# A change to a kernel

A Trainium2 kernel in raw Bass. Each change is traced through the code before it is run; then its result is given, and at the end why.

## The inputs

From the reference program:

~~~python
kernel_name = 'mk_adj_ffn_d1_adj_r2_003ea9'
~~~

The reference program's inputs, by name, type and shape:

~~~text
x: float32 [128, 128, 128]
adj: float32 [128, 128, 128]
L0_gnn_epsilon: float32 []
L0_gnn_W1: float32 [128, 512]
L0_gnn_b1: float32 [512]
L0_gnn_rms_weight: float32 [512]
L0_gnn_W2: float32 [512, 128]
L0_gnn_b2: float32 [128]
L0_ffn_ln1_w: float32 [128]
L0_ffn_ln2_w: float32 [128]
L0_ffn_wq: float32 [128, 128]
L0_ffn_wk: float32 [64, 128]
L0_ffn_wv: float32 [64, 128]
L0_ffn_wo: float32 [128, 128]
L0_ffn_router_w: float32 [8, 128]
L0_ffn_w1: float32 [8, 341, 128]
L0_ffn_w2: float32 [8, 128, 341]
L0_ffn_w3: float32 [8, 341, 128]
~~~

## The kernel

This version passes the check below. Parts that the changes do not touch are left out, as marked.

~~~python
import numpy as np
import concourse.bass as bass
from concourse import mybir
from contextlib import ExitStack
F32 = mybir.dt.float32
BF16 = mybir.dt.bfloat16
I32, U32 = mybir.dt.int32, mybir.dt.uint32
ALU = mybir.AluOpType
ACT = mybir.ActivationFunctionType
X_AXIS = mybir.AxisListType.X
BATCHES, TOKENS, DIM = 128, 128, 128
PER_GROUP = 4
GROUPS = BATCHES // PER_GROUP
COLS = PER_GROUP * TOKENS
GNN_HID = 512
GNN_CHUNKS = GNN_HID // 128
HEADS, KV_HEADS, HEAD_DIM = 4, 2, 32
EXPERTS = 8
HID = 341
# ... lines 20 to 23 left out
CHOICES = 2
LISTS = CHOICES * EXPERTS
# ... lines 26 to 30 left out
SORTED_ROWS = PAD_ROW + UNUSED * 128
DUMPS = LISTS + UNUSED
ROW_GATES, ROW_TOKEN, ROW = DIM, DIM + CHOICES, DIM + 4
UNROLL = 8
TURNS = TILES_PER_CHOICE // UNROLL
def gnn_attention_moe(nc, t):
    ctx = ExitStack()
    with ctx:
        def sb(name, shape, dt=F32):
            return ctx.enter_context(nc.sbuf_tensor(name, shape, dt))
# ... lines 41 to 44 left out
        ident = sb("ident_sb", [128, 128])
# ... lines 46 to 61 left out
        w2g = sb("w2g", [128, GNN_CHUNKS, DIM])
# ... lines 63 to 79 left out
        wr = sb("wr", [128, EXPERTS])
# ... lines 81 to 83 left out
        minus_half = sb("minus_half", [128, 8])
        ln_eps = sb("ln_eps", [128, PER_GROUP])
# ... lines 86 to 88 left out
        group_tokens = sb("group_tokens", [128, PER_GROUP])
# ... lines 90 to 102 left out
        rrms_cols = sb("rrms_cols", [128, COLS])
        hid = sb("hid", [128, GNN_CHUNKS, COLS])
        stats2 = sb("stats2", [128, PER_GROUP, 6])
        carry = sb("carry", [128, 1])
        mv2 = sb("mv2", [128, PER_GROUP, 2])
        var2 = sb("var2", [128, 2, PER_GROUP])
        rstd2 = sb("rstd2", [128, 2, PER_GROUP])
        ln2 = sb("ln2", [128, PER_GROUP, DIM])
        hn = sb("hn", [128, PER_GROUP, DIM])
        hnT = sb("hnT", [128, COLS])
        rope = sb("rope", [128, 4, COLS])
        qT = sb("qT", [128, COLS])
        kT = sb("kT", [128, COLS])
        v = sb("v", [128, PER_GROUP, KV_HEADS, HEAD_DIM])
        neg_max = sb("neg_max", [128, HEADS, PER_GROUP])
# ... lines 118 to 125 stand in the diff
        ss2 = sb("ss2", [128, PER_GROUP])
        ms2 = sb("ms2", [128, PER_GROUP])
        rrms2 = sb("rrms2", [128, PER_GROUP])
        flat = sb("flat", [128, PER_GROUP, DIM])
        rows = sb("rows", [128, PER_GROUP, ROW])
        flT = sb("flT", [128, COLS])
        logits = sb("logits", [128, PER_GROUP, EXPERTS])
        sorted8 = sb("sorted8", [128, PER_GROUP, EXPERTS])
        order8 = sb("order8", [128, PER_GROUP, EXPERTS], U32)
        order2 = sb("order2", [128, PER_GROUP, CHOICES])
        chosen = sb("chosen", [128, PER_GROUP, CHOICES, EXPERTS], BF16)
# ... lines 137 to 139 left out
        list_end = sb("list_end", [128, LISTS])
        rank = sb("rank", [128, PER_GROUP, LISTS])
        slot_f = sb("slot_f", [128, PER_GROUP, CHOICES])
        slot = sb("slot", [128, PER_GROUP, CHOICES], I32)
        ends_i = sb("ends_i", [1, LISTS], I32)
        count_f = sb("count_f", [1, LISTS])
        tiles_f = sb("tiles_f", [1, LISTS])
        first_tile = sb("first_tile", [1, CHOICES, EXPERTS + 1])
# ... lines 148 to 153 left out
        past_counts = past_row[:, 0:LISTS * FULL_TILES].rearrange("p (l n) -> p l n", l=LISTS)
        past = past_row[:, 0:TILES_PER_CHOICE * EXPERTS].rearrange("p (n e) -> p n e", e=EXPERTS)
        past_tiles = rope[0:1, :, :].rearrange("p h n -> p (h n)")[:, 0:TILES_PER_CHOICE * EXPERTS].rearrange(
            "p (n e) -> p n e", e=EXPERTS)
        tile_row = sb("tile_row", [1, CHOICES * TILES_PER_CHOICE], I32)
        tile_expert = sb("tile_expert", [1, CHOICES * TILES_PER_CHOICE], I32)
        zero_rows = sb("zero_rows", [128, DIM])
# ... lines 161 to 168 stand in the diff
        pa = [bank(f"pa{i}") for i in range(3)]
        pb = [bank(f"pb{i}") for i in range(5)]
        sems = {}
        def S(name):
            if name not in sems:
                sems[name] = sem(name)
            return sems[name]
        STAGED = [(mask_rows[:], hid[:, 0, :]), (ident_bf[:], ident[:]), (before_bf[:], hid[:, 1, 0:128]),
                  (ones_bf[:], ones[:])]
        CONSTS = [(ident[:], "ident"), (hid[:, 0:2, :], "narrow"), (cos[:], "cos"), (sin[:], "sin"), (index8[:], "index8"),
                  (list_base[:], "list_base"), (tile_no[:], "tile_no"), (tile_first[:], "tile_first"), (pad_tail[:], "pad_tail"),
                  (rows[:, :, ROW_TOKEN:ROW], "first_tokens")]
        WEIGHTS = [(w1g[:], "w1g"), (w1gT[:], "w1gT"), (b1g[:], "b1g"), (rmsw[:], "rmsw"), (w2g[:], "w2g"),
                   (b2g[:], "b2g"), (eps_col[:], "eps"), (norm1[:], "norm1"), (norm2[:], "norm2"), (wq[:], "wq"),
                   (wk2[:], "wk"), (wv[:], "wv"), (wo[:], "wo"), (wr[:], "wr")]
        EXPERT_WEIGHTS = [(w1e[:], "w1e"), (w3e[:], "w3e"), (w2e[:], "w2e")]
        consts_in, weights_in, experts_in = sem("consts_in"), sem("weights_in"), sem("experts_in")
        scattered = [[sem(f"scattered{n}{k}") for k in range(CHOICES)] for n in range(PER_GROUP)]
        tile_loaded = [sem(f"tile_loaded{u}") for u in range(UNROLL)]
        added = [sem(f"added{u}") for u in range(UNROLL)]
        init_stored = [sem(f"init_stored{u}") for u in range(2)]
        block = ctx.enter_context(nc.Block())
        def pipelined(eng, steps):
            lag = {"Z": 1, "A": 0, "B": -1, "C": -2, "D": -3}
            def turn(i, fixed):
                for stages, step in steps:
                    groups = {s: i + lag[s.upper()] for s in stages}
                    if fixed:
                        groups = {s: g if 0 <= g < GROUPS else None for s, g in groups.items()}
                    missing = [s for s, g in groups.items() if g is None]
                    if len(missing) < len(groups) and not any(s.isupper() for s in missing):
                        step(*groups.values())
            for i in range(-1, 4):
                turn(i, True)
            with eng.Fori(4, GROUPS - 1) as i:
                turn(i, False)
            for i in range(GROUPS - 1, GROUPS + 3):
                turn(i, True)
# ... lines 207 to 219 left out
        def since(n, first):
            return not isinstance(n, int) or n >= first
        def x1_of(g, lo=0, hi=COLS):
            return xs[:, bass.ds(g, 1), lo:hi].rearrange("p g n -> p (g n)")
        def pad_rows(eng, first_row, n, tails, padded):
            body = t["sorted"][bass.ds(first_row, 128 * n)].rearrange("(n p) c -> p n c", p=128)
            eng.dma_start(body[:, :, 0:DIM], zero_rows[:].unsqueeze(1).to_broadcast([128, n, DIM])).then_inc(padded, 16)
# ... lines 227 to 231 left out
        def _(sp):
# ... lines 233 to 242 left out
            def store_sums(c):
                sp.wait_ge(S("xs_done"), c + 1)
                sp.dma_start(t["out"][bass.ds(c * COLS, COLS)].rearrange("(b n) c -> n b c", b=PER_GROUP),
                             x1_of(c).rearrange("p (b c) -> p b c", b=PER_GROUP)).then_inc(S("sums_stored"), 16)
# ... lines 247 to 250 left out
            sp.dma_start(t["out"][ALL_TOKENS:ALL_TOKENS + 128 * DUMPS].rearrange("(n p) c -> p n c", p=128),
                         zero_rows[:].unsqueeze(1).to_broadcast([128, DUMPS, DIM])).then_inc(S("sums_stored"), 16)
# ... lines 253 to 264 left out
            for n in range(PER_GROUP):
                for k in range(CHOICES):
                    sp.wait_ge(scattered[n][k], 16 * GROUPS)
            sp.wait_ge(S("tables_done"), CHOICES)
            def second_pads():
                sp.wait_ge(S("padded_2"), 32 * EXPERTS)
            def load_tile(n, u):
                row = sp.value_load(tile_row[0:1, bass.ds(n, 1)], min_val=0, max_val=SORTED_ROWS - 128)
                if since(n, UNROLL):
                    sp.wait_ge(S("scaled"), n - UNROLL + 1)
                    sp.wait_ge(S("token_done"), n - UNROLL + 1)
                sp.dma_start(tile_in[:, u, :], t["sorted"][bass.ds(row, 128)]).then_inc(tile_loaded[u], 16)
            tiles(sp, load_tile, second_pads)
        @block.gpsimd
        def _(pool):
# ... lines 280 to 285 left out
            pool.memset(group_tokens[:], float(COLS))
# ... lines 287 to 290 left out
            def rstd_1(z):
                pool.wait_ge(S("mv1_done"), z + 1)
                pool.tensor_tensor(var1[:], mv1[:, :, 1], ln_eps[:], ALU.add).then_inc(S("var1_done"), 1)
                pool.wait_ge(S("var1_done"), z + 1)
                pool.wait_ge(S("ln1_done"), z)
                pool.tensor_tensor(rstd1[:], var1[:], minus_half[:, 0:4], ALU.pow).then_inc(S("rstd1_done"), 1)
            def add_b2(a):
                pool.wait_ge(S("ln1_done"), a + 1)
                x1 = x1_of(a).rearrange("p (b c) -> p b c", b=PER_GROUP)
                pool.tensor_tensor(x1, x1, b2g[:].unsqueeze(1).to_broadcast([128, PER_GROUP, DIM]),
                                   ALU.add).then_inc(S("b2_done"), 1)
            def rrms_1(a):
# ... lines 303 to 308 stand in the diff
                pool.tensor_scalar(var2[:, 1, :], mv2[:, :, 1], 1.0 + RMS_EPS, RMS_EPS * LN_EPS, ALU.mult,
# ... lines 310 to 317 stand in the diff
                pool.wait_ge(S("ms2_scaled"), c + 1)
                pool.tensor_tensor(ms2[:], ms2[:], rms_eps[:], ALU.add).then_inc(S("ms2_done"), 1)
                pool.wait_ge(S("ms2_done"), c + 1)
                pool.wait_ge(S("flat_done"), c)
                pool.tensor_tensor(rrms2[:], ms2[:], minus_half[:, 0:4], ALU.pow).then_inc(S("rrms2_done"), 1)
            def hold(before):
                pool.wait_ge(S("held_done"), before)
                pool.tensor_tensor(held[:], ln_eps[:, 0:1], rms_eps[:, 0:1], ALU.add).then_inc(S("held_done"), 1)
            def scatter(d):
                pool.wait_ge(S("slot_done"), d + 1)
                pool.wait_ge(S("gates_done"), d + 1)
                pool.wait_ge(S("flat_copied"), d + 1)
                hold(d)
                for n in range(PER_GROUP):
# ... lines 332 to 345 stand in the diff
            pool.wait_ge(S("sums_stored"), 16 * GROUPS + 16)
            def add_tile(n, u):
                pool.wait_ge(S("scaled"), n + 1)
                pool.wait_ge(S("token_done"), n + 1)
                hold(GROUPS + n)
                pool.indirect_dma_start(t["out"][:], bass.IndirectOffsetOnAxis(ap=token[:, u:u + 1], axis=0),
                                        expert_out[:, u, :], None, compute_op=ALU.add).then_inc(added[u], 16)
            def all_added():
                for u in range(UNROLL):
                    pool.wait_ge(added[u], 16 * TURNS)
            tiles(pool, add_tile, all_added)
            for u in range(UNROLL):
                pool.wait_ge(added[u], 32 * TURNS)
        @block.scalar
        def _(act):
# ... lines 361 to 363 left out
            def agg_out(a):
                act.wait_ge(S("agg_psum"), a + 1)
                act.wait_ge(S("hid_psum"), 4 * a)
                act.copy(agg[:], pa[2][:]).then_inc(S("agg_done"), 1)
            def diags(a):
# ... lines 369 to 373 left out
            def rrms_out(a):
                act.wait_ge(S("rrms_psum"), a + 1)
                act.wait_ge(S("scaled_done"), 4 * a)
                act.copy(rrms_cols[:], pa[2][:]).then_inc(S("rrms_cols_done"), 1)
            def silus(a):
                for c in range(GNN_CHUNKS):
                    act.wait_ge(S("scaled_done"), 4 * a + c + 1)
                    act.activation(hid[:, c, :], hid[:, c, :], ACT.Silu, scale=rmsw[:, c:c + 1]
                                   ).then_inc(S("silu_done"), 1)
            def hnT_out(b):
                act.wait_ge(S("hnT_psum"), b + 1)
                act.wait_ge(S("v_psum"), b)
                act.copy(hnT[:], pb[0][:]).then_inc(S("hnT_done"), 1)
            def v_out(b):
                act.wait_ge(S("v_psum"), b + 1)
                act.wait_ge(S("y_psum"), b)
                act.copy(v[:], pb[0][:, 0:256].rearrange("p (b g d) -> p b g d", b=4, g=2)).then_inc(S("v_done"), 1)
            def exps(b):
                for h in range(HEADS):
                    act.wait_ge(S("max_done"), 4 * b + h + 1)
                    act.wait_ge(S("pT_psum"), 4 * b)
                    act.wait_ge(S("rsum_done"), b)
                    for n in range(PER_GROUP):
                        last = act.activation(probs[:, h, n * 128:(n + 1) * 128], pb[1 + h][:, n * 128:(n + 1) * 128],
# ... lines 398 to 407 stand in the diff
                for n in range(PER_GROUP):
                    act.wait_ge(S("ss2_done"), 4 * c + n)
                    act.activation(x2_sq[:], x2[:, n, :], ACT.Square, accum_out=ss2[:, n:n + 1]
                                   ).then_inc(S("ss2_done"), 1)
# ... lines 412 to 417 stand in the diff
            def flat_copy(d):
# ... lines 419 to 439 stand in the diff
            def columns(n, u):
                act.wait_ge(S("tokT_psum"), n + 1)
                if since(n, 2):
                    act.wait_ge(S("u_psum"), n - 1)
                act.copy(tokT[:, u % 2, :], pa[0][:, 0:128]).then_inc(S("tokT_done"), 1)
            def hidden_columns(n, u):
                act.wait_ge(S("hhT_psum"), n + 1)
                if since(n, 2):
                    act.wait_ge(S("e_psum"), n - 1)
                for c, (lo, m) in enumerate(HID_CHUNKS):
                    if c != 1:
                        parts = slice(0, 2) if c == 0 else slice(2, 3)
                        last = act.copy(hhT[0:m, u % 2, parts, :],
                                        pa[1][0:m, 128 * parts.start:128 * parts.stop].rearrange(
                                            "p (c n) -> p c n", n=128))
                last.then_inc(S("hhT_done"), 1)
            def expert(n, u):
# ... lines 457 to 459 left out
                act.activation(act_g[:, u % 2, :], pb[u % 2][:, 0:HID], ACT.Silu).then_inc(S("g_done"), 1)
# ... lines 461 to 468 left out
        def _(dve):
# ... lines 470 to 472 left out
            half = HEAD_DIM // 2
# ... lines 474 to 481 left out
            dve.tensor_scalar(eps_ident[:], ident[:], eps_col[:, 0:1], None, ALU.mult).then_inc(S("prep"), 1)
# ... lines 483 to 486 left out
            dve.tensor_copy(wq_rot[:, :, half:], wq[:, :, 0:half]).then_inc(S("prep"), 1)
            dve.wait_ge(S("prep"), 2)
            dve.tensor_scalar(wk_rot[:, :, 0:half], wk[:, :, half:], -1.0, None, ALU.mult)
            dve.tensor_copy(wk_rot[:, :, half:], wk[:, :, 0:half]).then_inc(S("prep"), 1)
# ... lines 491 to 493 left out
            dve.tensor_reduce(ms_base[:], pa[2][:, 0:4], X_AXIS, ALU.add).then_inc(S("prep"), 1)
            dve.wait_ge(S("prep"), 4)
            dve.tensor_scalar(ms_least[:], ms_base[:], -1.0 / GNN_HID, None, ALU.mult)
            dve.tensor_scalar(ms_base[:], ms_base[:], 1.0 / GNN_HID, RMS_EPS, ALU.mult, ALU.add).then_inc(S("prep"), 1)
            def per_batch(ap):
                return ap.unsqueeze(1).to_broadcast([128, PER_GROUP, 128])
            def stats_1(z):
# ... lines 501 to 508 left out
                dve.tensor_tensor(adj_eps[:], adj_in[:], per_batch(eps_ident[:]), ALU.add).then_inc(S("adj_ready"), 1)
# ... lines 510 to 512 left out
            def norm_1(z):
                dve.wait_ge(S("rstd1_done"), z + 1)
                for n in range(PER_GROUP):
                    last = dve.tensor_scalar(ln1[:, n, :], x1_of(z, n * DIM, (n + 1) * DIM), mv1[:, n, 0:1], rstd1[:, n:n + 1],
                                             ALU.subtract, ALU.mult)
                last.then_inc(S("ln1_done"), 1)
            def gram_product(a):
                dve.wait_ge(S("gram_agg_psum"), a + 1)
                dve.wait_ge(S("ms_psum"), a)
                dve.scalar_tensor_tensor(agg_gram[:], pa[0][:], gram_b[:, 0:1], agg[:], ALU.add, ALU.mult
                                         ).then_inc(S("gram_product_done"), 1)
            def ms_out(a):
                dve.wait_ge(S("ms_psum"), a + 1)
                dve.tensor_scalar(ms[:], pa[2][:, 0:4], ms_least[:, 0:1], ms_base[:, 0:1], ALU.max, ALU.add
                                  ).then_inc(S("ms_done"), 1)
            def scale_hid(a, lo, hi):
                dve.wait_ge(S("rrms_cols_done"), a + 1)
# ... lines 530 to 536 stand in the diff
                scale_hid(a, 0, 2)
# ... lines 538 to 552 stand in the diff
                dve.tensor_copy(carry[:], stats2[:, 0, 0:1])
                for n in range(PER_GROUP):
                    last = dve.bn_aggr(mv2[:, n, :], stats2[:, n, :])
                last.then_inc(S("mv2_done"), 1)
            def x2_out(c):
                dve.wait_ge(S("wo_psum"), c + 1)
                dve.wait_ge(S("flat_done"), c)
                dve.tensor_tensor(x2[:].rearrange("p b c -> p (b c)"), pb[3][:], ln2[:].rearrange("p b c -> p (b c)"),
                                  ALU.add).then_inc(S("x2_done"), 1)
            def sums_out(c):
                dve.wait_ge(S("x2_done"), c + 1)
# ... lines 564 to 575 stand in the diff
                last.then_inc(S("ln2_done"), 1)
            def ropes(b):
                for n in range(4):
                    dve.wait_ge(S("qk_psum"), 4 * b + n + 1)
                    dve.tensor_tensor(rope[:, n, :].rearrange("p (b t) -> p b t", b=4),
                                      pb[1 + n][:].rearrange("p (b t) -> p b t", b=4), per_batch((cos, sin)[n % 2][:]),
                                      ALU.mult).then_inc(S("rope_done"), 1)
                    if n % 2:
                        dve.wait_ge(S("rope_done"), 4 * b + n + 1)
                        dve.wait_ge(S("s_psum"), 2 * b)
                        dve.tensor_tensor((kT, qT)[n // 2][:], rope[:, n - 1, :], rope[:, n, :], ALU.add
                                          ).then_inc(S("qk_done"), 1)
            def maxes(b):
                for h in range(HEADS):
                    dve.wait_ge(S("s_psum"), 2 * b + 1 + h // 2)
                    dve.wait_ge(S("probs_done"), 4 * b)
                    dve.tensor_reduce(neg_max[:, h, :], pb[1 + h][:].rearrange("p (b s) -> p b s", b=4), X_AXIS,
                                      ALU.max, negate=True).then_inc(S("max_done"), 1)
# ... lines 594 to 629 stand in the diff
                                             order2[:, :, k:k + 1].to_broadcast([128, PER_GROUP, EXPERTS]),
                                             ALU.is_equal)
                last.then_inc(S("chosen_done"), 1)
            def gates(d):
                dve.wait_ge(S("numer_done"), d + 1)
                dve.tensor_reduce(gate_sums[:, 0, :], numer8[:], X_AXIS, ALU.add)
                dve.tensor_tensor(gate_sums[:, 1, :], numer8[:, :, 0], numer8[:, :, 1], ALU.add
                                  ).then_inc(S("gate_steps"), 1)
                dve.wait_ge(S("gate_steps"), 3 * d + 1)
                dve.scalar_tensor_tensor(gate_sums[:, 2, :], gate_sums[:, 0, :], 1e-9, gate_sums[:, 1, :],
                                         ALU.mult, ALU.add).then_inc(S("gate_steps"), 1)
                dve.wait_ge(S("gate_steps"), 3 * d + 2)
                dve.reciprocal(gate_sums[:, 0, :], gate_sums[:, 2, :]).then_inc(S("gate_steps"), 1)
                dve.wait_ge(S("gate_steps"), 3 * d + 3)
                dve.wait_ge(S("rows_free"), d)
                dve.tensor_tensor(rows[:, :, ROW_GATES:ROW_GATES + CHOICES], numer8[:, :, 0:CHOICES],
                                  gate_sums[:, 0, :].unsqueeze(2).to_broadcast([128, PER_GROUP, CHOICES]),
# ... lines 647 to 658 stand in the diff
                                  ).then_inc(S("slot_steps"), 1)
                dve.wait_ge(S("slot_steps"), 3 * d + 3)
# ... lines 661 to 669 stand in the diff
                ins.then_inc(S("table_steps"), 1)
                dve.wait_ge(S("table_steps"), steps[0])
            dve.tensor_copy(ends_i[:], list_end[0:1, :]).then_inc(S("ends_done"), 1)
            link(dve.tensor_tensor(count_f[:], list_end[0:1, :], list_base[0:1, :], ALU.subtract))
            lists = [1, LISTS, FULL_TILES]
            link(dve.tensor_tensor(past_counts, count_f[:].unsqueeze(2).to_broadcast(lists),
                                   tile_first[:].unsqueeze(1).to_broadcast(lists), ALU.is_gt))
            link(dve.tensor_reduce(tiles_f[:], past_counts, X_AXIS, ALU.add))
            link(dve.memset(first_tile[:], 0.0))
            for e in range(EXPERTS):
                link(dve.tensor_tensor(first_tile[:, :, e + 1], first_tile[:, :, e],
                                       tiles_f[:].rearrange("p (k e) -> p k e", k=CHOICES)[:, :, e], ALU.add))
            wide = [1, TILES_PER_CHOICE, EXPERTS]
            for k in range(CHOICES):
                part = slice(k * TILES_PER_CHOICE, (k + 1) * TILES_PER_CHOICE)
                link(dve.tensor_tensor(past, tile_no[:].unsqueeze(2).to_broadcast(wide),
                                       first_tile[:, k, 1:].unsqueeze(1).to_broadcast(wide), ALU.is_ge))
# ... lines 687 to 711 left out
            def scale_out(n, u, turn, choice):
# ... lines 713 to 716 left out
                dve.tensor_scalar(expert_out[:, u, :], (pb[4], pa[2])[u % 2][:, 0:DIM], tile_in[:, u, gate:gate + 1],
                                  None, ALU.mult).then_inc(S("scaled"), 1)
# ... lines 719 to 734 left out
            for u in range(UNROLL - 2, UNROLL):
                scale_out(TILES - UNROLL + u, u, 2 * TURNS - 1, 1)
        @block.tensor
        def _(pe):
# ... lines 739 to 742 left out
            def cols(n):
                return slice(n * 128, (n + 1) * 128)
            for c in range(GNN_CHUNKS):
                pe.matmul(pa[0][:, 0:128], w1gT[:, c, :], w1gT[:, c, :], start=(c == 0), stop=(c == GNN_CHUNKS - 1))
            for c in range(GNN_CHUNKS):
# ... lines 748 to 775 stand in the diff
                for n in range(PER_GROUP):
                    last = pe.matmul(pa[2][:, n:n + 1], agg_gram[:, cols(n)], hid_inv[:], start=True, stop=True)
                last.then_inc(S("ms_psum"), 1)
            def spread(a):
                pe.wait_ge(S("diag_done"), a + 1)
# ... lines 781 to 790 stand in the diff
                for c in range(2, 4):
                    pe.wait_ge(S("scaled_done"), 4 * a + c - 1)
                    pe.matmul(pa[c % 2][:], w1g[:, cols(c)], agg[:], start=True, stop=True).then_inc(S("hid_psum"), 1)
            def gnn_out(a):
# ... lines 795 to 811 stand in the diff
                    pe.matmul(pb[1 + n][:], w[:].rearrange("p h d -> p (h d)"), hnT[:], start=True,
                              stop=True).then_inc(S("qk_psum"), 1)
                for n in range(PER_GROUP):
                    last = pe.matmul(pb[0][:, 64 * n:64 * n + 64], hnT[:, cols(n)], wv[:], start=True, stop=True)
                last.then_inc(S("v_psum"), 1)
            def scores(b):
                pe.wait_ge(S("qk_done"), 2 * b + 2)
                for half in range(2):
                    heads = range(2 * half, 2 * half + 2)
                    for h in heads:
                        pe.matmul(pb[1 + h][:], ident_bf[:], mask_rows[:], start=True, stop=False)
                    for n in range(PER_GROUP):
                        for h in heads:
                            part = slice(32 * h, 32 * h + 32)
                            last = pe.matmul(pb[1 + h][:, cols(n)], qT[part, cols(n)], kT[part, cols(n)], start=False,
                                             stop=(n == 3))
                    last.then_inc(S("s_psum"), 1)
            def probs_turn(b):
                for h in range(HEADS):
                    pe.wait_ge(S("probs_done"), 4 * b + h + 1)
# ... lines 832 to 872 stand in the diff
            pe.wait_ge(S("slot_done"), GROUPS)
            def expert_of(n):
                return pe.value_load(tile_expert[0:1, bass.ds(n, 1)], min_val=0, max_val=EXPERTS - 1)
            def up(n, u, e):
                pe.wait_ge(S("tokT_done"), n + 1)
                if since(n, 2):
                    pe.wait_ge(S("g_done"), n - 1)
                pe.matmul(pb[u % 2][:, 0:HID], tokT[:, u % 2, :], w1e[:, bass.ds(e, 1), :]
                          .rearrange("p e n -> p (e n)"), start=True, stop=True).then_inc(S("g_psum"), 1)
                if since(n, 2):
                    pe.wait_ge(S("hh_done"), n - 1)
                pe.matmul(pb[2 + u % 2][:, 0:HID], tokT[:, u % 2, :], w3e[:, bass.ds(e, 1), :]
                          .rearrange("p e n -> p (e n)"), start=True, stop=True).then_inc(S("u_psum"), 1)
            def down(n, u, e):
                pe.wait_ge(S("hhT_done"), n + 1)
                if since(n, 2):
                    pe.wait_ge(S("scaled"), n - 1)
                for c, (lo, m) in enumerate(HID_CHUNKS):
                    last = pe.matmul((pb[4], pa[2])[u % 2][:, 0:DIM], hhT[0:m, u % 2, c, :],
                                     w2e[0:m, bass.ds(e, 1), c, :].rearrange("p e n -> p (e n)"),
                                     start=(c == 0), stop=(c == 2))
                last.then_inc(S("e_psum"), 1)
            def token_turn(n, u, turn):
                pe.wait_ge(tile_loaded[u], 16 * turn + 16)
                if since(n, 1):
                    pe.wait_ge(S("tokT_done"), n)
                pe.transpose(pa[0][:, 0:128], tile_in[:, u, 0:DIM], ident[:]).then_inc(S("tokT_psum"), 1)
            def hidden_turn(n, u):
                pe.wait_ge(S("hh_done"), n + 1)
                if since(n, 1):
                    pe.wait_ge(S("hhT_done"), n)
                for c, (lo, m) in enumerate(HID_CHUNKS):
# ... lines 905 to 923 stand in the diff
                turn(i)
            turn(2 * TURNS - 1)
            hidden_turn(TILES - 1, 1)
            down(TILES - 2, 0, expert_of(TILES - 2))
            down(TILES - 1, 1, expert_of(TILES - 1))
def tables():
    inv_freq = 1.0 / 10000.0 ** (np.arange(0, HEAD_DIM, 2, dtype=np.float32) / HEAD_DIM)
# ... lines 931 to 934 left out
    before = np.zeros((128, COLS))
    before[:, 0:128] = np.arange(128)[:, None] < np.arange(128)[None, :]
    partition = np.arange(128, dtype=np.float32)
    pad_tail = np.zeros((128, DUMPS, ROW - DIM), np.float32)
    pad_tail[:, :, ROW_TOKEN - DIM] = ALL_TOKENS + 128 * np.arange(DUMPS)[None, :] + partition[:, None]
# ... lines 940 to 997 left out
~~~

## The check

Each version is built for the chip and then run in the instruction-level simulator with its race detector on. The run must end, and the outputs must be finite and agree with the reference within bounds. A version can fail by a data race, a semaphore race, a deadlock, NaN or inf, wrong values, a read of memory that it has not written, or a refusal by the build. The simulator fills memory that was never written with NaN and refuses most reads of bytes that still belong to an earlier tile.

## Change 1, to the kernel above

~~~diff
--- before.py
+++ after.py
@@ -118,8 +118,8 @@
         probs = sb("probs", [128, HEADS, COLS])
         probsT = sb("probsT", [128, HEADS, COLS])
         prob_sums = sb("prob_sums", [128, PER_GROUP, HEADS])
-        rsum = sb("rsum", [128, PER_GROUP, HEADS])
-        y = sb("y", [128, PER_GROUP, DIM])
+        rsum = sb("rsum", [128, PER_GROUP, HEADS, HEAD_DIM])
+        rsumT = sb("rsumT", [128, COLS])
         yT = sb("yT", [128, COLS])
         x2 = sb("x2", [128, PER_GROUP, DIM])
         x2_sq = sb("x2_sq", [128, DIM])
@@ -161,8 +161,9 @@
         pad_tail = sb("pad_tail", [128, DUMPS, ROW - DIM])
         tile_in = sb("tile_in", [128, UNROLL, ROW])
         tokT = sb("tokT", [128, 2, 128])
-        act_g = sb("act_g", [128, 2, HID])
-        hh = sb("hh", [128, 2, HID])
+        expert_space = probsT[:].rearrange("p h n -> p (h n)")
+        act_g, hh = (expert_space[:, 2 * n * HID:2 * (n + 1) * HID].rearrange("p (u n) -> p u n", u=2)
+                     for n in range(2))
         hhT = sb("hhT", [128, 2, 3, 128])
         expert_out = sb("expert_out", [128, UNROLL, DIM])
         token = sb("token", [128, UNROLL], I32)
@@ -303,6 +304,14 @@
                 pool.wait_ge(S("ms_done"), a + 1)
                 pool.wait_ge(S("diag_done"), a)
                 pool.tensor_tensor(rrms[:], ms[:], minus_half[:, 0:4], ALU.pow).then_inc(S("rrms_done"), 1)
+            def tokens_step(d):
+                if isinstance(d, int) and d == 0:
+                    return
+                for n in range(PER_GROUP):
+                    for k in range(CHOICES):
+                        pool.wait_ge(scattered[n][k], 16 * d)
+                pool.tensor_tensor(rows[:, :, ROW_TOKEN], rows[:, :, ROW_TOKEN], group_tokens[:], ALU.add
+                                   ).then_inc(S("rows_free"), 1)
             def rstd_2(a):
                 pool.wait_ge(S("mv2_done"), a + 1)
                 pool.tensor_tensor(var2[:, 0, :], mv2[:, :, 1], ln_eps[:], ALU.add)
@@ -310,8 +319,9 @@
                                    ALU.add).then_inc(S("var2_done"), 1)
                 pool.wait_ge(S("var2_done"), a + 1)
                 pool.wait_ge(S("ln2_done"), a)
-                pool.tensor_tensor(rstd2[:].rearrange("p a b -> p (a b)"), var2[:].rearrange("p a b -> p (a b)"),
-                                   minus_half[:, 0:8], ALU.pow).then_inc(S("rstd2_done"), 1)
+                for r in (1, 0):
+                    pool.tensor_tensor(rstd2[:, r, :], var2[:, r, :], minus_half[:, 0:4], ALU.pow
+                                       ).then_inc(S("rstd2_done"), 1)
             def rrms_2(c):
                 pool.wait_ge(S("ss2_done"), 4 * c + 4)
                 pool.tensor_tensor(ms2[:], ss2[:], dim_inv[:], ALU.mult).then_inc(S("ms2_scaled"), 1)
@@ -332,14 +342,8 @@
                     for k in range(CHOICES):
                         pool.indirect_dma_start(t["sorted"][:], bass.IndirectOffsetOnAxis(ap=slot[:, n, k:k + 1], axis=0),
                                                 rows[:, n, :], None).then_inc(scattered[n][k], 16)
-            def next_tokens(d):
-                for n in range(PER_GROUP):
-                    for k in range(CHOICES):
-                        pool.wait_ge(scattered[n][k], 16 * d + 16)
-                pool.tensor_tensor(rows[:, :, ROW_TOKEN], rows[:, :, ROW_TOKEN], group_tokens[:], ALU.add
-                                   ).then_inc(S("rows_free"), 1)
-            pipelined(pool, [("A", rrms_1), ("C", rrms_2), ("D", scatter), ("D", next_tokens), ("A", add_b2),
-                             ("Z", rstd_1), ("A", rstd_2)])
+            pipelined(pool, [("A", add_b2), ("D", tokens_step), ("A", rrms_1), ("C", rrms_2), ("Z", rstd_1),
+                             ("D", scatter), ("A", rstd_2)])
             pool.wait_ge(S("ends_done"), 1)
             for n in range(EXPERTS, LISTS):
                 pad_list(pool, n, S("padded_2"))
@@ -398,10 +402,10 @@
                                               ACT.Exp, bias=neg_max[:, h, n:n + 1],
                                               accum_out=prob_sums[:, n, h:h + 1])
                     last.then_inc(S("probs_done"), 1)
-            def yT_out(c):
-                act.wait_ge(S("yT_psum"), c + 1)
-                act.wait_ge(S("wo_psum"), c)
-                act.copy(yT[:], pb[2][:]).then_inc(S("yT_done"), 1)
+            def rsumT_out(b):
+                act.wait_ge(S("rsumT_psum"), b + 1)
+                act.wait_ge(S("yT_done"), b)
+                act.copy(rsumT[:], pb[1][:]).then_inc(S("rsumT_done"), 1)
             def x2_squares(c):
                 act.wait_ge(S("x2_done"), c + 1)
                 act.wait_ge(S("ms2_done"), c)
@@ -412,6 +416,7 @@
             def flat_out(c):
                 act.wait_ge(S("rrms2_done"), c + 1)
                 act.wait_ge(S("flT_psum"), c)
+                act.wait_ge(S("flat_copied"), c)
                 for n in range(PER_GROUP):
                     last = act.activation(flat[:, n, :], x2[:, n, :], ACT.Copy, scale=rrms2[:, n:n + 1])
                 last.then_inc(S("flat_done"), 1)
@@ -419,21 +424,21 @@
                 act.wait_ge(S("flat_done"), d + 1)
                 act.wait_ge(S("rows_free"), d)
                 act.copy(rows[:, :, 0:DIM], flat[:]).then_inc(S("flat_copied"), 1)
-            def flT_out(c):
-                act.wait_ge(S("flT_psum"), c + 1)
-                act.wait_ge(S("router_psum"), c)
-                act.copy(flT[:], pa[2][:]).then_inc(S("flT_done"), 1)
-            def logits_out(c):
-                act.wait_ge(S("router_psum"), c + 1)
-                act.wait_ge(S("order_done"), 4 * c)
-                act.copy(logits[:], pa[2][:, 0:32].rearrange("p (b e) -> p b e", b=4)).then_inc(S("logits_done"), 1)
+            def flT_out(d):
+                act.wait_ge(S("flT_psum"), d + 1)
+                act.wait_ge(S("router_psum"), d)
+                act.copy(flT[:], pb[2][:]).then_inc(S("flT_done"), 1)
+            def logits_out(d):
+                act.wait_ge(S("router_psum"), d + 1)
+                act.wait_ge(S("order_done"), 4 * d)
+                act.copy(logits[:], pb[4][:, 0:32].rearrange("p (b e) -> p b e", b=4)).then_inc(S("logits_done"), 1)
             def numerators(d):
                 act.wait_ge(S("under_max_done"), d + 1)
                 act.wait_ge(S("gates_done"), d)
                 act.activation(numer8[:], under_max[:], ACT.Exp).then_inc(S("numer_done"), 1)
-            pipelined(act, [("C", yT_out), ("A", agg_out), ("D", numerators), ("D", flat_copy), ("C", x2_squares),
-                            ("B", hnT_out), ("A", diags), ("B", v_out), ("A", rrms_out), ("C", flat_out),
-                            ("C", flT_out), ("B", exps), ("C", logits_out), ("A", silus)])
+            pipelined(act, [("A", agg_out), ("D", flT_out), ("D", logits_out), ("C", x2_squares), ("B", hnT_out),
+                            ("A", diags), ("B", v_out), ("A", rrms_out), ("D", numerators), ("D", flat_copy),
+                            ("C", flat_out), ("B", exps), ("A", silus), ("B", rsumT_out)])
             act.wait_ge(experts_in, 16 * len(EXPERT_WEIGHTS))
             act.activation(w1e[:], w1e[:], ACT.Copy, scale=norm2[:, 0:1])
             act.activation(w3e[:], w3e[:], ACT.Copy, scale=norm2[:, 0:1]).then_inc(S("experts_scaled"), 1)
@@ -530,7 +535,7 @@
                 for c in range(lo, hi):
                     dve.wait_ge(S("hid_psum"), 4 * a + c + 1)
                     if c == 0:
-                        dve.wait_ge(S("gnn_psum"), a)
+                        dve.wait_ge(S("gnn_psum"), 2 * a)
                     dve.scalar_tensor_tensor(hid[:, c, :], pa[c % 2][:], b1g[:, c:c + 1], rrms_cols[:],
                                              ALU.add, ALU.mult).then_inc(S("scaled_done"), 1)
             def scale_hid_1(a):
@@ -538,15 +543,15 @@
             def scale_hid_2(a):
                 scale_hid(a, 2, 4)
             def x1_out(a):
-                dve.wait_ge(S("gnn_psum"), a + 1)
                 dve.wait_ge(S("b2_done"), a + 1)
-                dve.tensor_tensor(x1_of(a), pa[0][:], x1_of(a), ALU.add
-                                  ).then_inc(S("x1_done"), 1)
-            def stats_2(a):
-                dve.wait_ge(S("x1_done"), a + 1)
-                dve.tensor_copy(carry[:], ln_eps[:, 0:1])
-                for n in range(PER_GROUP):
-                    last = dve.bn_stats(stats2[:, n, :], x1_of(a, n * DIM, (n + 1) * DIM))
+                for half in range(2):
+                    x1 = x1_of(a, half * COLS // 2, (half + 1) * COLS // 2)
+                    dve.wait_ge(S("gnn_psum"), 2 * a + half + 1)
+                    dve.tensor_tensor(x1, pa[half][:, 0:COLS // 2], x1, ALU.add).then_inc(S("x1_done"), 1)
+                    dve.wait_ge(S("x1_done"), 2 * a + half + 1)
+                    dve.tensor_copy(carry[:], ln_eps[:, 0:1])
+                    for n in range(2 * half, 2 * half + 2):
+                        last = dve.bn_stats(stats2[:, n, :], x1_of(a, n * DIM, (n + 1) * DIM))
                 last.then_inc(S("stats2_done"), 1)
                 dve.wait_ge(S("stats2_done"), a + 1)
                 dve.wait_ge(S("var2_done"), a)
@@ -564,12 +569,13 @@
                 dve.tensor_tensor(x1_of(c), x1_of(c), x2[:].rearrange("p b c -> p (b c)"), ALU.add
                                   ).then_inc(S("xs_done"), 1)
             def norm_2(b):
-                dve.wait_ge(S("rstd2_done"), b + 1)
+                dve.wait_ge(S("rstd2_done"), 2 * b + 1)
                 dve.wait_ge(S("hnT_psum"), b)
                 for n in range(PER_GROUP):
                     last = dve.tensor_scalar(hn[:, n, :], x1_of(b, n * DIM, (n + 1) * DIM), mv2[:, n, 0:1],
                                              rstd2[:, 1, n:n + 1], ALU.subtract, ALU.mult)
                 last.then_inc(S("hn_done"), 1)
+                dve.wait_ge(S("rstd2_done"), 2 * b + 2)
                 for n in range(PER_GROUP):
                     last = dve.tensor_scalar(ln2[:, n, :], x1_of(b, n * DIM, (n + 1) * DIM), mv2[:, n, 0:1],
                                              rstd2[:, 0, n:n + 1], ALU.subtract, ALU.mult)
@@ -594,36 +600,36 @@
             def probsT_out(b):
                 dve.wait_ge(S("y_psum"), b)
                 for h in range(HEADS):
+                    if h == HEADS - 1:
+                        dve.wait_ge(S("probs_done"), 4 * b + 4)
+                        dve.wait_ge(S("rsumT_psum"), b)
+                        dve.reciprocal(rsum[:], prob_sums[:].unsqueeze(3).to_broadcast(
+                            [128, PER_GROUP, HEADS, HEAD_DIM])).then_inc(S("rsum_done"), 1)
                     dve.wait_ge(S("pT_psum"), 4 * b + h + 1)
                     dve.tensor_copy(probsT[:, h, :], pb[1 + h][:]).then_inc(S("pT_done"), 1)
-            def y_out(b):
-                dve.wait_ge(S("probs_done"), 4 * b + 4)
-                dve.reciprocal(rsum[:], prob_sums[:]).then_inc(S("rsum_done"), 1)
+            def yT_out(b):
                 dve.wait_ge(S("y_psum"), b + 1)
-                dve.wait_ge(S("rsum_done"), b + 1)
-                dve.wait_ge(S("yT_psum"), b)
-                dve.tensor_tensor(y[:].rearrange("p b (h d) -> p b h d", h=HEADS),
-                                  pb[0][:].rearrange("p (b h d) -> p b h d", b=4, h=HEADS),
-                                  rsum[:].unsqueeze(3).to_broadcast([128, PER_GROUP, HEADS, HEAD_DIM]), ALU.mult
-                                  ).then_inc(S("y_done"), 1)
-            def choose(c):
-                dve.wait_ge(S("logits_done"), c + 1)
-                dve.wait_ge(S("gates_done"), c)
+                dve.wait_ge(S("rsumT_done"), b + 1)
+                dve.wait_ge(S("wo_psum"), b)
+                dve.tensor_tensor(yT[:], pb[0][:], rsumT[:], ALU.mult).then_inc(S("yT_done"), 1)
+            def choose(d):
+                dve.wait_ge(S("logits_done"), d + 1)
+                dve.wait_ge(S("gates_done"), d)
                 dve.tensor_copy(order2[:], logits[:, :, 0:CHOICES])
                 for n in range(PER_GROUP):
                     last = dve.max(sorted8[:, n, :], logits[:, n, :])
                 last.then_inc(S("sorted_done"), 1)
-                dve.wait_ge(S("sorted_done"), c + 1)
-                dve.wait_ge(S("numer_done"), c)
+                dve.wait_ge(S("sorted_done"), d + 1)
+                dve.wait_ge(S("numer_done"), d)
                 dve.tensor_tensor(under_max[:], sorted8[:],
                                   sorted8[:, :, 0:1].to_broadcast([128, PER_GROUP, EXPERTS]), ALU.subtract
                                   ).then_inc(S("under_max_done"), 1)
                 for n in range(PER_GROUP):
                     dve.max_index(order8[:, n, :], sorted8[:, n, :], logits[:, n, :]).then_inc(S("order_done"), 1)
-                dve.wait_ge(S("order_done"), 4 * c + 4)
+                dve.wait_ge(S("order_done"), 4 * d + 4)
                 dve.tensor_copy(order2[:], order8[:, :, 0:CHOICES]).then_inc(S("order2_done"), 1)
-                dve.wait_ge(S("order2_done"), c + 1)
-                dve.wait_ge(S("rank_psum"), c)
+                dve.wait_ge(S("order2_done"), d + 1)
+                dve.wait_ge(S("rank_psum"), d)
                 for k in range(CHOICES):
                     last = dve.tensor_tensor(chosen[:, :, k, :],
                                              index8[:].unsqueeze(1).to_broadcast([128, PER_GROUP, EXPERTS]),
@@ -647,12 +653,12 @@
                                   ALU.mult).then_inc(S("gates_done"), 1)
             def slots(d):
                 dve.wait_ge(S("rank_psum"), d + 1)
-                dve.tensor_tensor(rank[:], pa[1][:, 0:64].rearrange("p (b l) -> p b l", b=4),
+                dve.tensor_tensor(rank[:], pb[0][:, 0:64].rearrange("p (b l) -> p b l", b=4),
                                   list_end[:].unsqueeze(1).to_broadcast([128, PER_GROUP, LISTS]), ALU.add
                                   ).then_inc(S("slot_steps"), 1)
                 dve.wait_ge(S("slot_steps"), 3 * d + 1)
                 dve.tensor_tensor(rank[:], rank[:], chosen[:].rearrange("p b k e -> p b (k e)"), ALU.mult)
-                dve.tensor_tensor(list_end[:], list_end[:], pa[1][:, 64:80], ALU.add).then_inc(S("slot_steps"), 1)
+                dve.tensor_tensor(list_end[:], list_end[:], pb[0][:, 64:80], ALU.add).then_inc(S("slot_steps"), 1)
                 dve.wait_ge(S("slot_steps"), 3 * d + 2)
                 dve.tensor_reduce(slot_f[:].rearrange("p b k -> p (b k)"),
                                   rank[:].rearrange("p b (k e) -> p (b k) e", k=CHOICES), X_AXIS, ALU.add
@@ -661,9 +667,9 @@
                 dve.wait_ge(S("rows_free"), d)
                 dve.tensor_copy(slot[:], slot_f[:]).then_inc(S("slot_done"), 1)
             pipelined(dve, [("C", x2_out), ("C", sums_out), ("A", gram_product), ("B", norm_2), ("A", ms_out),
-                            ("D", slots), ("D", gates), ("B", ropes), ("A", scale_hid_1), ("B", maxes),
-                            ("A", scale_hid_2), ("B", probsT_out), ("C", choose), ("Z", stats_1), ("Z", norm_1),
-                            ("B", y_out), ("A", x1_out), ("A", stats_2)])
+                            ("D", choose), ("B", ropes), ("A", scale_hid_1), ("D", slots), ("D", gates),
+                            ("Z", stats_1), ("B", maxes), ("A", scale_hid_2), ("B", probsT_out), ("Z", norm_1),
+                            ("B", yT_out), ("A", x1_out)])
             steps = [0]
             def link(ins):
                 steps[0] += 1
@@ -748,28 +754,21 @@
                 pe.matmul(pa[1][:, 0:1], w1gT[:, c, :], b1g[:, c:c + 1], start=(c == 0), stop=(c == GNN_CHUNKS - 1))
             pe.matmul(pa[2][:, 0:GNN_CHUNKS], ones[:], b1g_sq[:], start=True, stop=True).then_inc(S("gram_psum"), 1)
             pe.wait_ge(S("prep"), 5)
-            def aggregate(a, d):
+            def aggregate(a):
                 pe.wait_ge(S("ln1_done"), a + 1)
                 pe.wait_ge(S("adj_ready"), a + 1)
                 pe.wait_ge(S("rrms_cols_done"), a)
-                if d is not None:
-                    pe.wait_ge(S("logits_done"), d + 1)
                 for n in range(PER_GROUP):
                     last = pe.matmul(pa[2][:, cols(n)], ln1[:, n, :], adj_eps[:, n, :], start=True, stop=True)
                 last.then_inc(S("agg_psum"), 1)
-            def y_turn(c):
-                pe.wait_ge(S("y_done"), c + 1)
-                for n in range(PER_GROUP):
-                    last = pe.transpose(pb[2][:, cols(n)], y[:, n, :], ident[:])
-                last.then_inc(S("yT_psum"), 1)
-            def project(c):
-                pe.wait_ge(S("yT_done"), c + 1)
+            def project(b):
+                pe.wait_ge(S("yT_done"), b + 1)
                 for n in range(PER_GROUP):
                     last = pe.matmul(pb[3][:, cols(n)], yT[:, cols(n)], wo[:], start=True, stop=True)
                 last.then_inc(S("wo_psum"), 1)
             def gram_aggregate(a):
                 pe.wait_ge(S("agg_done"), a + 1)
-                pe.wait_ge(S("x1_done"), a)
+                pe.wait_ge(S("x1_done"), 2 * a)
                 pe.matmul(pa[0][:], gram[:], agg[:], start=True, stop=True).then_inc(S("gram_agg_psum"), 1)
             def mean_square(a):
                 pe.wait_ge(S("gram_product_done"), a + 1)
@@ -781,10 +780,7 @@
                 pe.wait_ge(S("ms_done"), a + 1)
                 pe.matmul(pa[2][:], ones[:], diag[:].rearrange("p b n -> p (b n)"), start=True,
                           stop=True).then_inc(S("rrms_psum"), 1)
-            def hidden_1(a, d):
-                pe.wait_ge(S("gram_product_done"), a + 1)
-                if d is not None:
-                    pe.wait_ge(S("slot_steps"), 3 * d + 2)
+            def hidden_1(a):
                 for c in range(2):
                     pe.matmul(pa[c][:], w1g[:, cols(c)], agg[:], start=True, stop=True).then_inc(S("hid_psum"), 1)
             def hidden_2(a):
@@ -795,17 +791,21 @@
                 pe.wait_ge(S("silu_done"), 4 * a + 4)
                 for n in range(PER_GROUP):
                     for c in range(GNN_CHUNKS):
-                        last = pe.matmul(pa[0][:, cols(n)], hid[:, c, cols(n)], w2g[:, c, :],
+                        last = pe.matmul(pa[n // 2][:, cols(n % 2)], hid[:, c, cols(n)], w2g[:, c, :],
                                          start=(c == 0), stop=(c == GNN_CHUNKS - 1))
-                last.then_inc(S("gnn_psum"), 1)
+                    if n % 2:
+                        last.then_inc(S("gnn_psum"), 1)
             def hn_turn(b):
                 pe.wait_ge(S("hn_done"), b + 1)
-                pe.wait_ge(S("y_done"), b)
+                pe.wait_ge(S("yT_done"), b)
                 for n in range(PER_GROUP):
                     last = pe.transpose(pb[0][:, cols(n)], hn[:, n, :], ident[:])
                 last.then_inc(S("hnT_psum"), 1)
-            def qkv(b, c):
+            def qkv(b, c, d):
                 pe.wait_ge(S("hnT_done"), b + 1)
+                pe.wait_ge(S("rsumT_done"), b)
+                if d is not None:
+                    pe.wait_ge(S("logits_done"), d + 1)
                 if c is not None:
                     pe.wait_ge(S("x2_done"), c + 1)
                 for n, w in enumerate((wk, wk_rot, wq, wq_rot)):
@@ -832,41 +832,49 @@
                     for n in range(PER_GROUP):
                         last = pe.transpose(pb[1 + h][:, cols(n)], probs[:, h, cols(n)], ident[:])
                     last.then_inc(S("pT_psum"), 1)
-            def attend(b):
+            def attend(b, d):
                 pe.wait_ge(S("pT_done"), 4 * b + 4)
                 pe.wait_ge(S("v_done"), b + 1)
+                if d is not None:
+                    pe.wait_ge(S("slot_steps"), 3 * d + 2)
                 for n in range(PER_GROUP):
                     for h in range(HEADS):
-                        at = n * DIM + h * HEAD_DIM
-                        last = pe.matmul(pb[0][:, at:at + HEAD_DIM], probsT[:, h, cols(n)], v[:, n, h // 2, :],
-                                         start=True, stop=True)
+                        last = pe.matmul(pb[0][32 * h:32 * h + 32, cols(n)], v[:, n, h // 2, :],
+                                         probsT[:, h, cols(n)], start=True, stop=True)
                 last.then_inc(S("y_psum"), 1)
-            def flat_turn(a, c):
-                pe.wait_ge(S("flat_done"), c + 1)
-                pe.wait_ge(S("logits_done"), c)
-                if a is not None:
-                    pe.wait_ge(S("rrms_cols_done"), a + 1)
-                for n in range(PER_GROUP):
-                    last = pe.transpose(pa[2][:, cols(n)], flat[:, n, :], ident[:])
+            def rsum_turn(b):
+                pe.wait_ge(S("rsum_done"), b + 1)
+                for n in range(PER_GROUP):
+                    last = pe.transpose(pb[1][:, cols(n)], rsum[:, n, :, :].rearrange("p h d -> p (h d)"), ident[:])
+                last.then_inc(S("rsumT_psum"), 1)
+            def flat_turn(d):
+                pe.wait_ge(S("flat_done"), d + 1)
+                pe.wait_ge(S("flT_done"), d)
+                for n in range(PER_GROUP):
+                    last = pe.transpose(pb[2][:, cols(n)], flat[:, n, :], ident[:])
                 last.then_inc(S("flT_psum"), 1)
-            def router(c):
-                pe.wait_ge(S("flT_done"), c + 1)
-                for n in range(PER_GROUP):
-                    last = pe.matmul(pa[2][:, 8 * n:8 * n + 8], flT[:, cols(n)], wr[:], start=True, stop=True)
+            def router(d):
+                pe.wait_ge(S("flT_done"), d + 1)
+                pe.wait_ge(S("logits_done"), d)
+                for n in range(PER_GROUP):
+                    last = pe.matmul(pb[4][:, 8 * n:8 * n + 8], flT[:, cols(n)], wr[:], start=True, stop=True)
                 last.then_inc(S("router_psum"), 1)
-            def ranks(d):
+            def ranks(d, b):
                 pe.wait_ge(S("chosen_done"), d + 1)
+                pe.wait_ge(S("slot_steps"), 3 * d)
+                if b is not None:
+                    pe.wait_ge(S("v_done"), b + 1)
                 of = [chosen[:, n, :, :].rearrange("p k e -> p (k e)") for n in range(PER_GROUP)]
                 for n in range(PER_GROUP + 1):
-                    out = pa[1][:, LISTS * n:LISTS * (n + 1)]
+                    out = pb[0][:, LISTS * n:LISTS * (n + 1)]
                     terms = [(ones_bf, of[m]) for m in range(n)] + [(before_bf, of[n]) for _ in range(n < PER_GROUP)]
                     for m, (rows_of, ones_of) in enumerate(terms):
                         last = pe.matmul(out, rows_of[:], ones_of, start=(m == 0), stop=(m == len(terms) - 1))
                 last.then_inc(S("rank_psum"), 1)
-            pipelined(pe, [("C", y_turn), ("Ad", aggregate), ("C", project), ("A", gram_aggregate), ("D", ranks),
-                           ("A", mean_square), ("B", hn_turn), ("Bc", qkv), ("A", spread), ("Ad", hidden_1),
-                           ("aC", flat_turn), ("B", scores), ("A", hidden_2), ("B", probs_turn), ("C", router),
-                           ("B", attend), ("A", gnn_out)])
+            pipelined(pe, [("A", aggregate), ("D", flat_turn), ("A", gram_aggregate), ("D", router),
+                           ("A", mean_square), ("B", hn_turn), ("Bcd", qkv), ("A", spread), ("A", hidden_1),
+                           ("Db", ranks), ("B", scores), ("A", hidden_2), ("B", probs_turn), ("Bd", attend),
+                           ("B", rsum_turn), ("A", gnn_out), ("B", project)])
             pe.wait_ge(S("experts_scaled"), 1)
             pe.wait_ge(S("tables_done"), CHOICES)
             pe.wait_ge(S("logits_done"), GROUPS)
@@ -905,19 +913,20 @@
                     last = pe.transpose(pa[1][0:m, cols(c)], hh[:, u % 2, lo:lo + m], ident[:])
                 last.then_inc(S("hhT_psum"), 1)
             def turn(i):
-                e = expert_of(UNROLL * i)
+                before = [expert_of(UNROLL * i - 2 + k) if since(UNROLL * i, 1) else None for k in range(2)]
+                experts = [expert_of(UNROLL * i)]
                 for u in range(UNROLL):
                     n = UNROLL * i + u
-                    up(n, u, e)
+                    up(n, u, experts[u])
                     if u + 1 < UNROLL:
                         token_turn(n + 1, u + 1, i)
-                        e = expert_of(n + 1)
+                        experts.append(expert_of(n + 1))
                     elif not (isinstance(n, int) and n == TILES - 1):
                         token_turn(n + 1, 0, i + 1)
                     if since(n, 1):
                         hidden_turn(n - 1, u + 1)
                     if since(n, 2):
-                        down(n - 2, u, expert_of(n - 2))
+                        down(n - 2, u, experts[u - 2] if u >= 2 else before[u])
             token_turn(0, 0, 0)
             turn(0)
             with pe.Fori(1, 2 * TURNS - 1) as i:
~~~

### Trace

1. Hunks in order.
 - Buffers: `rsum` grows to [128,4,4,32], `y` becomes `rsumT`, and `act_g`/`hh` become views of `probsT`.
 - Pool: `tokens_step` replaces `next_tokens`; the `rstd2` pow splits in two (`rstd2_done` 2 per group); steps are reordered.
 - ACT: `rsumT_out` (pb[1]) is new, `yT_out` leaves, `flat_out` gains a `flat_copied` wait, `flT_out` reads pb[2], `logits_out` reads pb[4].
 - DVE: `gnn_psum` and `x1_done` count 2 per group, `x1_out` works in halves with the statistics, `norm_2` waits twice, `rsum` is made in `probsT_out`, `yT_out` multiplies, `choose` moves to stage D, `slots` reads pb[0].
 - PE: `attend` writes the transposed result, `rsum_turn` is new, `flat_turn`, `router` and `ranks` change banks, `project` moves to B.
 - Expert loop: expert numbers are kept in lists.

2. Buffers. `rsum` goes from 64 to 2048 bytes, `y` and `rsumT` are both 2048, and 2·2·341·4 = 5456 bytes leave, so space shrinks. `probsT` has 2048 columns; `act_g` takes 0:682 and `hh` takes 682:1364, which are disjoint. Can ACT write `act_g` while `attend(31)` still reads `probsT`? The expert activation consumes `up`'s output, which PE issues after `attend(31)`; PE matmuls complete in program order. `project(31)` also waits `yT_done` 32, which needs `y_psum` 32. `hh` follows in the same chain. Closed.

3. Tokens. For d=0 the step returns, so `rows` keeps the loaded first tokens. For d=1 it waits `scattered` at 16, adds 512 and gives `rows_free` 1. `flat_copy(d)`, `gates(d)` and `slots(d)` wait `rows_free` at d, so the counts agree at d=0, 1, 15 and 31. In the `Fori`, i=4..30 gives d=1..27, where the addition is always wanted. Does the scatter DMA see the Pool's write? `scatter(d)` waits `flat_copied` d+1, whose producer waited `rows_free` d. The old `slot` values are protected because `slots(d)` waits `rows_free` d before its copy, after all scatters of d-1. No printed line needs `rows_free` 32.

4. `rstd2`. r=1 raises the count to 2a+1, r=0 to 2a+2. `norm_2` reads row 1 after 2b+1 and row 0 after 2b+2. The rewrite waits `ln2_done` a, after both reads. The next `var2` write needs `mv2_done` from `x1_out(a)`, later on DVE than `norm_2(a-1)`, which waited for both pows. Closed.

5. GNN halves. `gnn_out` puts n=0,1 in pa[0][0:256] and n=2,3 in pa[1][0:256], incrementing at n=1 and n=3. `x1_out(a)` waits 2a+1 and 2a+2, reading matching halves of `x1_of(a)`. While DVE reads pa[0], PE writes pa[1], another bank. Each `bn_stats` pair follows a wait on `x1_done` 2a+half+1. `gram_aggregate(a)` waits 2a, so both banks are free. `scale_hid` waits `gnn_psum` 2a before overwriting `hid`.

6. `hidden_1` loses `gram_product_done`. Could it overwrite pa[0] under `gram_product`? `mean_square(a)` has `pe.wait_ge(S("gram_product_done"), a + 1)` and stands earlier on PE. `slots` no longer uses pa[1], and the router no longer uses pa[2], so the dropped d-waits guarded nothing that remains.

7. Attention result. `v[:, n, h // 2, :]` is [128,32] and `probsT[:, h, cols(n)]` is [128,128], so lhsT.T @ rhs is [32,128] and goes to partitions 32h:32h+32. The Trainium skill's TensorE page places small-M outputs at 0/32/64/96 as column tiles, so h=0..3 are legal. Does `start=True` of one head clear another's sums? The Trainium skill's PSUM page limits the clearing to bank and written quadrants; heads sit in different quadrants, and each matmul is a complete group. The contents are y transposed, row 32h+d, column 128n+t.

8. The divisor. `rsum[t,n,h,:]` repeats one reciprocal 32 times; transposing each n gives row 32h+d, column 128n+t, matching step 7. `yT_out` has one PSUM input, pb[0], and one SBUF input, `rsumT`. The reciprocal waits `probs_done` 4b+4 and `rsumT_psum` b; `exps` waits `rsum_done` b before reusing `prob_sums`. `rsumT_out(b)` waits `yT_done` b, and `yT_out(b)` waits `wo_psum` b. All three buffers are guarded against overwrite.

9. Bank pb[0] in turn 10 (b=9, d=7). `hn_turn(9)` waits `yT_done` 9. The v matmuls follow `hnT_done` 10. `ranks(7)` waits `v_done` 10. DVE reads columns 0:64 and 64:80, reaching `slot_steps` 23. `attend(9,7)` waits 23, then writes. In turn 33, b is missing, but `project(31)` already waited for the last `yT_out`; `ranks(30)` waits `slot_steps` 90. In turn 34 `ranks(31)` waits 93.

10. Other banks. pb[1]: `rsum_turn` follows `attend`'s wait `pT_done` 4b+4; the next `qkv` waits `rsumT_done` b. pb[2]: `flat_turn` follows the previous turn's `attend`; `router` and `qkv` follow its copy through `flT_done` and `logits_done`. pb[4]: `router(d)` waits `logits_done` d, and `qkv` waits d+1. pb[3]: `project` follows `pT_done`, and `qkv` waits `x2_done` c+1. In the tail, `flat_turn(d)` waits `flT_done` d.

11. `flat` and `choose`. Stage C `flat_out(c)` stands after stage D `flat_copy(c-1)` on ACT and waits both `flat_copied` c and `flT_psum` c, so both readers are done. `chosen` is rewritten only after `rank_psum` d, and `slots(d-1)` preceded it on DVE and after its read waited `slot_steps` 3(d-1)+2. `logits_out` waits `order_done` 4d.

12. Is there a cycle in a full turn? PE's `router` needs ACT's second step, `mean_square` needs DVE's third, and `hn_turn` needs `norm_2`, whose inputs come from the previous turn. `qkv` needs `logits_out`, `hnT_out` and `x2_out`, all early. `ranks` needs `choose` and `v_out`; `slots` comes after `scale_hid_1`, which needs only `hidden_1`, ahead of `ranks`. `gates` needs `numerators`, after `rrms_out`, fed by `spread`. `attend` needs `probsT_out`. That waits for `rsum_turn` only of the previous group. `rsumT_out` follows `silus`, which needs only `scale_hid_2`, earlier on DVE. `yT_out` then runs before `project`. Pool reaches `rstd_1` after `rrms_2`, both ahead of DVE's `norm_1`; `scatter` and then `rstd_2` close its turn. No cycle appears.

13. Turn -1 runs only Z steps; i=3 is the first d=0, where `attend(2,0)` waits 2, reachable. The stage strings "Bcd", "Db" and "Bd" pass arguments in the declared order.

14. Expert numbers. For u=0,1 `before` holds tiles 8i-2 and 8i-1; for u=2..7 `experts[u-2]` is tile 8i+u-2. In turn 0 the `None` entries are not used because n<2. Loads per full turn fall from 16 to 10, though values live longer; the Trainium skill does not say how many registers that takes, and about four are live at once.

15. Nothing found fails. The riskiest new access is `attend` writing pb[0] after `ranks` and `slots` used it, closed by `pe.wait_ge(S("slot_steps"), 3 * d + 2)`. Remaining doubt lies in left-out lines that might use the recounted semaphores. The forecast is a pass.

Verdict before the run: it passes the check (chance of passing: 89 in 100).

### Result

The version passed the check.

## Why change 1 passed

A near version failed with a data race:

~~~text
PsumBankConflict: PSUM bank conflict (core 0): DVE READ(pa0) and the earlier PE WRITE(pa0) both use PSUM bank 0, partitions 0-31, and nothing orders them: the earlier instruction is PE instruction #37 and engine DVE is only synchronized with PE instructions through #27.
Prior Instruction I-4598 :  PE Matmult out=[dt.float32@pa0_set+384:[[512, 128], [1, 128]]] in=[dt.float32@w2g_set+128:[[512, 128], [1, 128]], dt.float32@hid_set+896:[[2048, 128], [1, 128]]] start_tensor_calc=False stop_tensor_calc=False tile_size=(128, 128) tile_position=(0, 0) 
[cut]
~~~

From that version to this one (the hunks that bear on the fault; 2 others are left out):

~~~diff
--- before.py
+++ after.py
@@ -544,18 +544,14 @@
                 scale_hid(a, 2, 4)
             def x1_out(a):
-                def stats(n):
-                    return dve.bn_stats(stats2[:, n, :], x1_of(a, n * DIM, (n + 1) * DIM))
                 dve.wait_ge(S("b2_done"), a + 1)
-                for n in range(PER_GROUP):
-                    row = x1_of(a, n * DIM, (n + 1) * DIM)
-                    dve.wait_ge(S("gnn_psum"), 4 * a + n + 1)
-                    if n:
-                        dve.wait_ge(S("x1_done"), 4 * a + n)
-                    dve.tensor_tensor(row, pa[0][:, n * DIM:(n + 1) * DIM], row, ALU.add).then_inc(S("x1_done"), 1)
-                    if n:
-                        stats(n - 1)
-                dve.wait_ge(S("x1_done"), 4 * a + 4)
-                dve.tensor_copy(carry[:], ln_eps[:, 0:1])
-                stats(PER_GROUP - 1).then_inc(S("stats2_done"), 1)
+                for half in range(2):
+                    x1 = x1_of(a, half * COLS // 2, (half + 1) * COLS // 2)
+                    dve.wait_ge(S("gnn_psum"), 2 * a + half + 1)
+                    dve.tensor_tensor(x1, pa[half][:, 0:COLS // 2], x1, ALU.add).then_inc(S("x1_done"), 1)
+                    dve.wait_ge(S("x1_done"), 2 * a + half + 1)
+                    dve.tensor_copy(carry[:], ln_eps[:, 0:1])
+                    for n in range(2 * half, 2 * half + 2):
+                        last = dve.bn_stats(stats2[:, n, :], x1_of(a, n * DIM, (n + 1) * DIM))
+                last.then_inc(S("stats2_done"), 1)
                 dve.wait_ge(S("stats2_done"), a + 1)
                 dve.wait_ge(S("var2_done"), a)
@@ -796,7 +792,8 @@
                 for n in range(PER_GROUP):
                     for c in range(GNN_CHUNKS):
-                        last = pe.matmul(pa[0][:, cols(n)], hid[:, c, cols(n)], w2g[:, c, :],
+                        last = pe.matmul(pa[n // 2][:, cols(n % 2)], hid[:, c, cols(n)], w2g[:, c, :],
                                          start=(c == 0), stop=(c == GNN_CHUNKS - 1))
-                    last.then_inc(S("gnn_psum"), 1)
+                    if n % 2:
+                        last.then_inc(S("gnn_psum"), 1)
             def hn_turn(b):
                 pe.wait_ge(S("hn_done"), b + 1)
~~~

The easiest place to break was `x1_out` reading the GNN result while `gnn_out` is still issuing matmuls. In this version `pe.matmul(pa[n // 2][:, cols(n % 2)]` puts n=0,1 in pa[0] and n=2,3 in pa[1], and `if n % 2:` signals once per finished half. DVE waits `2 * a + half + 1`, then reads `pa[half][:, 0:COLS // 2]`. While it reads pa[0], the rest of `gnn_out` writes only pa[1], and the second read waits for the last matmul of `gnn_out`.

The near version kept all four n in `pa[0]`, signalled after each and read each piece at `4 * a + n + 1`. Its message names a PE write at `pa0_set+384` with `w2g_set+128` and `hid_set+896`, which is n=3, c=1. DVE was synchronized through #27. Counting back four matmuls per n from #37, #27 is n=0, c=3, so the reader is likely the n=0 add. The columns are disjoint but the bank is the same.

The deciding rule comes from the message ("both use PSUM bank 0, partitions 0-31, and nothing orders them"), and the PSUM page agrees: order engines by bank and quadrant, not by address. That the near version would collide on a chip is not run; the simulator pass does not settle the chip either.

The trace in hindsight. The forecast was right. Step 5 decided it: "While DVE reads pa[0], PE writes pa[1], another bank" is the very property that the near version lacked. Step 12 has one false phrase: `scale_hid_1`, "which needs only `hidden_1`". It also waits `dve.wait_ge(S("rrms_cols_done"), a + 1)`, hence `rrms_out` and `spread`, and `gnn_psum` at 2a. `spread` stands before `hidden_1` on PE, and `rrms_out` needs nothing from `ranks`, so the conclusion of no cycle stands. The pass settles for the simulator the doubts in steps 14 and 15: values held longer in the expert loop, and left-out lines that might use the recounted semaphores. Step 14's count of live values did not establish a register limit.

To carry over. When a consumer is changed to start on part of a matmul result, check that PE's remaining writes go to another PSUM bank or quadrant than the one being read, or are ordered after the read; disjoint columns with a semaphore per piece are not enough.
